# Start-up weight loading and splitting: staging buffer moved, the Q/K/V split cut into parts, the other weights split on GpSimd, first V evacuations shared, early VectorE work reordered

A Trainium2 kernel in raw Bass, reviewed for correctness before it was run.

## The reference

~~~python
import numpy as np
import jax
import jax.numpy as jnp
def _softmax(x, axis=-1):
    return jax.nn.softmax(x, axis=axis)
def _gelu(x):
    return jax.nn.gelu(x, approximate=True)
def _silu(x):
    return jax.nn.silu(x)
def _sigmoid(x):
    return jax.nn.sigmoid(x)
def _layernorm(x, axis=-1, eps=1e-05):
    m = jnp.mean(x, axis=axis, keepdims=True)
    v = jnp.var(x, axis=axis, keepdims=True)
    return (x - m) / jnp.sqrt(v + eps)
def _scatter_add(tgt, idx, src, axis=0):
    return tgt.at[idx].add(src)
def _segment_sum(src, seg, n):
    return jax.ops.segment_sum(src, seg, n)
kernel_name = 'mk_seq_postln_d1_jaxref_r8_594410'
def setup_inputs(seed: int=0):
    np.random.seed(seed)
    _w = jnp.asarray
    def _L0_attn_setup():
        import jax, jax.numpy as jnp
        import numpy as np
        B, T, D = (1, 256, 128)
        H, DH, DV, DF = (16, 64, 64, 512)
        EPS_LN = 1e-05
        EPS_DEN = 1e-06
        def _layernorm(x, g, b):
            m = jnp.mean(x, axis=-1, keepdims=True)
            v = jnp.mean((x - m) ** 2, axis=-1, keepdims=True)
            return (x - m) / jnp.sqrt(v + EPS_LN) * g + b
        def _phi(x):
            return jax.nn.elu(x) + 1.0
        def _linear_attention(x, Wq, Wk, Wv, Wo):
            b, t, d = x.shape
            Q = _phi((x @ Wq).reshape(b, t, H, DH)).transpose(0, 2, 1, 3)
            K = _phi((x @ Wk).reshape(b, t, H, DH)).transpose(0, 2, 1, 3)
            V = (x @ Wv).reshape(b, t, H, DV).transpose(0, 2, 1, 3)
            KV = jnp.einsum('bhti,bhtj->bhtij', K, V)
            S = jnp.cumsum(KV, axis=2)
            z = jnp.cumsum(K, axis=2)
            num = jnp.einsum('bhti,bhtij->bhtj', Q, S)
            den = jnp.maximum(jnp.einsum('bhti,bhti->bht', Q, z), EPS_DEN)[..., None]
            out = (num / den).transpose(0, 2, 1, 3).reshape(b, t, H * DV)
            return out @ Wo
        key = jax.random.key(seed)
        ks = jax.random.split(key, 8)
        s = 0.02
        return {'x': jax.random.normal(ks[0], (B, T, D), dtype=jnp.float32), 'ln1_g': jnp.ones((D,), jnp.float32), 'ln1_b': jnp.zeros((D,), jnp.float32), 'Wq': jax.random.normal(ks[1], (D, H * DH), jnp.float32) * s, 'Wk': jax.random.normal(ks[2], (D, H * DH), jnp.float32) * s, 'Wv': jax.random.normal(ks[3], (D, H * DV), jnp.float32) * s, 'Wo': jax.random.normal(ks[4], (H * DV, D), jnp.float32) * s, 'ln2_g': jnp.ones((D,), jnp.float32), 'ln2_b': jnp.zeros((D,), jnp.float32), 'Wf1': jax.random.normal(ks[5], (D, DF), jnp.float32) * s, 'Wf2': jax.random.normal(ks[6], (DF, D), jnp.float32) * s}
    _L0_attn_in = _L0_attn_setup()
    def _L0_ffn_setup():
        import jax, jax.numpy as jnp
        import numpy as np
        B, S, H, F, E, K = (4, 256, 128, 512, 8, 2)
        key = jax.random.key(seed)
        ks = jax.random.split(key, 4)
        sc = lambda d: 1.0 / np.sqrt(d)
        return {'x': jax.random.normal(ks[0], (B, S, H), jnp.float32), 'gate_w': jax.random.normal(ks[1], (H, E), jnp.float32) * sc(H), 'gate_b': jnp.zeros((E,), jnp.float32), 'w1': jax.random.normal(ks[2], (E, H, F), jnp.float32) * sc(H), 'b1': jnp.zeros((E, F), jnp.float32), 'w2': jax.random.normal(ks[3], (E, F, H), jnp.float32) * sc(F), 'b2': jnp.zeros((E, H), jnp.float32)}
    _L0_ffn_in = _L0_ffn_setup()
    _d = {'L0_attn_x': _L0_attn_in['x'], 'L0_attn_ln1_g': _L0_attn_in['ln1_g'], 'L0_attn_ln1_b': _L0_attn_in['ln1_b'], 'L0_attn_Wq': _L0_attn_in['Wq'], 'L0_attn_Wk': _L0_attn_in['Wk'], 'L0_attn_Wv': _L0_attn_in['Wv'], 'L0_attn_Wo': _L0_attn_in['Wo'], 'L0_attn_ln2_g': _L0_attn_in['ln2_g'], 'L0_attn_ln2_b': _L0_attn_in['ln2_b'], 'L0_attn_Wf1': _L0_attn_in['Wf1'], 'L0_attn_Wf2': _L0_attn_in['Wf2'], 'L0_ffn_gate_w': _L0_ffn_in['gate_w'], 'L0_ffn_gate_b': _L0_ffn_in['gate_b'], 'L0_ffn_w1': _L0_ffn_in['w1'], 'L0_ffn_b1': _L0_ffn_in['b1'], 'L0_ffn_w2': _L0_ffn_in['w2'], 'L0_ffn_b2': _L0_ffn_in['b2']}
    _x0 = _d['L0_attn_x']
    _d['L0_attn_x'] = jax.random.normal(jax.random.fold_in(jax.random.key(seed), 1), (8, 512, 128), dtype=_x0.dtype)
    del _x0
    return _d
def reference(L0_attn_x, L0_attn_ln1_g, L0_attn_ln1_b, L0_attn_Wq, L0_attn_Wk, L0_attn_Wv, L0_attn_Wo, L0_attn_ln2_g, L0_attn_ln2_b, L0_attn_Wf1, L0_attn_Wf2, L0_ffn_gate_w, L0_ffn_gate_b, L0_ffn_w1, L0_ffn_b1, L0_ffn_w2, L0_ffn_b2):
    def _L0_attn_ref(x, ln1_g, ln1_b, Wq, Wk, Wv, Wo, ln2_g, ln2_b, Wf1, Wf2):
        import jax, jax.numpy as jnp
        import numpy as np
        B, T, D = (1, 256, 128)
        H, DH, DV, DF = (16, 64, 64, 512)
        EPS_LN = 1e-05
        EPS_DEN = 1e-06
        def _layernorm(x, g, b):
            m = jnp.mean(x, axis=-1, keepdims=True)
            v = jnp.mean((x - m) ** 2, axis=-1, keepdims=True)
            return (x - m) / jnp.sqrt(v + EPS_LN) * g + b
        def _phi(x):
            return jax.nn.elu(x) + 1.0
        def _linear_attention(x, Wq, Wk, Wv, Wo):
            b, t, d = x.shape
            Q = _phi((x @ Wq).reshape(b, t, H, DH)).transpose(0, 2, 1, 3)
            K = _phi((x @ Wk).reshape(b, t, H, DH)).transpose(0, 2, 1, 3)
            V = (x @ Wv).reshape(b, t, H, DV).transpose(0, 2, 1, 3)
            KV = jnp.einsum('bhti,bhtj->bhtij', K, V)
            S = jnp.cumsum(KV, axis=2)
            z = jnp.cumsum(K, axis=2)
            num = jnp.einsum('bhti,bhtij->bhtj', Q, S)
            den = jnp.maximum(jnp.einsum('bhti,bhti->bht', Q, z), EPS_DEN)[..., None]
            out = (num / den).transpose(0, 2, 1, 3).reshape(b, t, H * DV)
            return out @ Wo
        x = x + _linear_attention(_layernorm(x, ln1_g, ln1_b), Wq, Wk, Wv, Wo)
        h = _layernorm(x, ln2_g, ln2_b)
        x = x + jax.nn.gelu(h @ Wf1, approximate=False) @ Wf2
        return x
    def _L0_ffn_ref(x, gate_w, gate_b, w1, b1, w2, b2):
        import jax, jax.numpy as jnp
        import numpy as np
        B, S, H, F, E, K = (4, 256, 128, 512, 8, 2)
        Bb, Ss, Hh = x.shape
        xf = x.reshape(-1, Hh)
        gate = jax.nn.softmax(xf @ gate_w + gate_b)
        topv, topi = jax.lax.top_k(gate, K)
        topv = topv / topv.sum(-1, keepdims=True)
        combine = (jax.nn.one_hot(topi, gate.shape[-1], dtype=xf.dtype) * topv[..., None]).sum(1)
        def body(acc, p):
            w1e, b1e, w2e, b2e, ce = p
            h = jax.nn.relu(xf @ w1e + b1e)
            y = h @ w2e + b2e
            return (acc + y * ce[:, None], None)
        acc0 = jnp.zeros_like(xf)
        out, _ = jax.lax.scan(body, acc0, (w1, b1, w2, b2, combine.T))
        return out.reshape(Bb, Ss, Hh)
    x = L0_attn_x
    x = _layernorm(x + _L0_attn_ref(x, L0_attn_ln1_g, L0_attn_ln1_b, L0_attn_Wq, L0_attn_Wk, L0_attn_Wv, L0_attn_Wo, L0_attn_ln2_g, L0_attn_ln2_b, L0_attn_Wf1, L0_attn_Wf2), axis=-1)
    x = _layernorm(x + _L0_ffn_ref(x, L0_ffn_gate_w, L0_ffn_gate_b, L0_ffn_w1, L0_ffn_b1, L0_ffn_w2, L0_ffn_b2), axis=-1)
    return x
_drawn_inputs = setup_inputs
def setup_inputs(seed=0):
    import zlib
    import numpy as np
    out = dict(_drawn_inputs(seed))
    spreads = {'L0_attn_ln1_g': (1.0, 0.6),
     'L0_attn_ln1_b': (0.0, 0.317),
     'L0_attn_ln2_g': (1.0, 0.587),
     'L0_attn_ln2_b': (0.0, 0.351),
     'L0_ffn_gate_b': (0.0, 0.1),
     'L0_ffn_b1': (0.0, 0.1),
     'L0_ffn_b2': (0.0, 0.1)}
    factors = {'L0_attn_Wq': 66.408, 'L0_attn_Wk': 22.733}
    for name, (base, spread) in spreads.items():
        noise = np.random.default_rng([zlib.crc32(name.encode()), seed]).standard_normal(out[name].shape)
        drawn = base * np.exp(spread * noise) if base else spread * noise
        out[name] = jnp.asarray(drawn.astype(out[name].dtype))
    for name, factor in factors.items():
        out[name] = (out[name] * factor).astype(out[name].dtype)
    return out
~~~

## The kernel before

This version passed the check below.

Parts that the change does not touch are left out, as marked.

~~~python
from contextlib import ExitStack
import concourse.bass as bass
from concourse import mybir
F32 = mybir.dt.float32
F32R = mybir.dt.float32r
BF16 = mybir.dt.bfloat16
U32 = mybir.dt.uint32
I32 = mybir.dt.int32
ALU = mybir.AluOpType
ACT = mybir.ActivationFunctionType
AX = mybir.AxisListType
P = 128
B, T, D = 8, 512, 128
CH = T // P
H, DH = 16, 64
PAIRS = H // 2
DV1 = DH + 1
NF = 4
F = NF * P
E = 8
TOKENS = B * T
EPS_LN = 1e-5
EPS_DEN = 1e-6
WIDE = 2 * P
REGION = TOKENS + WIDE
PAIR_ROWS = 2 * TOKENS
ROW = 132
TILES = 39
RING = 8
YRING = 4
EARLY = 16
DUMMY = TILES - PAIR_ROWS // WIDE
PAD_DEST = PAIR_ROWS
DUMMY_DEST = PAD_DEST + E * WIDE
WORK = 19
RESULTS = DUMMY_DEST + E * WIDE
TWO_ROWS = 2 * T * (B - 2)
SETTLED = TWO_ROWS // WIDE + E - 1
BESIDE = 3
UNITS = [(b, 0, CH) for b in range(B - 2)] + [(b, c, CH // 2) for b in (B - 2, B - 1) for c in (0, CH // 2)]
def build(nc, x_d, ln1_g, ln1_b, wq_d, wk_d, wv_d, wo_d, ln2_g, ln2_b, wf1_d, wf2_d,
          gate_w, gate_b, w1_d, b1_d, w2_d, b2_d, out_d):
    rows_d = nc.dram_tensor("routed_rows", (E * REGION + DUMMY * WIDE, ROW), F32, kind="Internal").ap()
    res_d = nc.dram_tensor("expert_results", (RESULTS, D), F32, kind="Internal").ap()
    x3_d = nc.dram_tensor("moe_input", (TOKENS, D), F32, kind="Internal").ap()
    with ExitStack() as ctx:
        def sb(name, shape, dt=F32):
            return ctx.enter_context(nc.sbuf_tensor(name, shape, dt))
        def sem(name):
            return ctx.enter_context(nc.semaphore(name))
# ... lines 51 to 61 left out
        b2_rows = stage[:, :, :].rearrange("p a f -> p (a f)")
        ident = sb("ident", [P, P])
        causal = sb("causal", [P, P])
        before = sb("before", [P, P], BF16)
        ones_b = sb("ones_b", [P, P], BF16)
        cols = sb("cols", [P, 4])
        neg_half = sb("neg_half", [P, CH])
        iota_e = sb("iota_e", [P, E])
        gw = sb("gw", [P, E])
        gb = sb("gb", [P, E])
        v_aug = sb("v_aug", [P, CH * H * DV1])
        va = v_aug[:, :].rearrange("p (c h j) -> p c h j", c=CH, h=H)
        hT = [[sb(f"hT{n}_{k}", [P, T], F32R) for k in ("hi", "lo")] for n in range(2)]
        h2T = [sb(f"h2T_{k}", [P, T], F32R) for k in ("hi", "lo")]
        gT = [sb(f"gT_{k}", [P, NF, T], F32R) for k in ("hi", "lo")]
        oT = [sb(f"oT_{k}", [P, T], F32R) for k in ("hi", "lo")]
        state = sb("state", [P, CH - 1, DV1])
        routed = sb("routed", [P, CH, 2, ROW])
        work = sb("work", [P, WORK * T])
        spot = [0]
        def take(n, back=None):
            if back is not None:
                spot[0] = back
            a = spot[0]
            spot[0] += n
# ... lines 87 to 115 left out
        MS = TOKENS // WIDE
        gt32 = take(E * MS).rearrange("p (e m) -> p e m", e=E)
        REST = TILES - EARLY
# ... lines 119 to 178 left out
        u_rs = sb("u_rs", [P, len(UNITS), CH])
        u_nmr = sb("u_nmr", [P, len(UNITS), CH])
        def ps(name, n):
            return ctx.enter_context(nc.psum_tensor(name, [P, n * 512], F32))
        bkA, bkB, bkC = (ps(n, 1)[:, :] for n in ("bank_q", "bank_k", "bank_u"))
        sc_banks = ps("banks_sc", 2)[:, :]
        o_banks = ps("banks_o", 2)[:, :]
        bkY = ps("bank_y", 1)[:, :]
        bkE, bkF = sc_banks[:, 0:512], sc_banks[:, 512:1024]
        bkG, bkH = o_banks[:, 0:512], o_banks[:, 512:1024]
        bank = [bkA, bkB, bkC, bkE, bkF, bkG, bkH, bkY]
        ld_stage = [sem(f"ld_stage{n}") for n in range(2)]
        ld_wq, ld_wk, ld_wvo, ld_small, ld_w2_b1, ld_b2 = (
            sem(n) for n in ("ld_wq", "ld_wk", "ld_wvo", "ld_small", "ld_w2_b1", "ld_b2"))
        ld_xln, ld_xres = sem("ld_xln"), sem("ld_xres")
        cst, cst_dve, whi, wlo, w1hi, w1lo = (sem(n) for n in ("cst", "cst_dve", "whi", "wlo", "w1hi", "w1lo"))
        q_mm, k_mm, v_mm, sc_mm, kt_mm, u_mm, o_mm, ot_mm, wo_mm = (
            sem(n) for n in ("q_mm", "k_mm", "v_mm", "sc_mm", "kt_mm", "u_mm", "o_mm", "ot_mm", "wo_mm"))
        q_relu, q_exp, k_relu, k_exp, v_sb, kt_sb, ot_hi, yT_sb = (
            sem(n) for n in ("q_relu", "q_exp", "k_relu", "k_exp", "v_sb", "kt_sb", "ot_hi", "yT_sb"))
        q_phi, k_phi, a_msk, s_part, s_sb, o_den, o_sb, ot_lo = (
            sem(n) for n in ("q_phi", "k_phi", "a_msk", "s_part", "s_sb", "o_den", "o_sb", "ot_lo"))
        ln_st, ln_mv, ln_ve, ln_r, ln_x = ([sem(f"{a}{n}") for n in range(3)]
                                           for a in ("ln_st", "ln_mv", "ln_ve", "ln_r", "ln_x"))
        f1_mm, yt_mm, h2_mm, ff1_mm, ff2_mm, y2_mm, x3_mm, gate_mm, rank_mm = (
            sem(n) for n in ("f1_mm", "yt_mm", "h2_mm", "ff1_mm", "ff2_mm", "y2_mm", "x3_mm", "gate_mm", "rank_mm"))
# ... lines 205 to 222 left out
        CST_ALL = 14
        PLAN_EARLY = 17
        PLAN_CLASSES = PLAN_EARLY + 5
        PLAN_DONE = PLAN_CLASSES + 18
        HALF = NF // 2
        TP_STEPS = 4
        RK_STEPS = 5
        def applied(u):
            return sum(n for _, _, n in UNITS[:u])
        def apart(eng):
            eng.wait_ge(nh_set, 1)
        block = ctx.enter_context(nc.Block())
        @block.sync
        def _(sp):
            sp.dma_start(xln, x_of(0)).then_inc(ld_xln, 16)
            sp.dma_start(v_aug[:, 0:1024], wq_d).then_inc(ld_wq, 16)
            sp.dma_start(v_aug[:, 1024:2048], wk_d).then_inc(ld_wk, 16)
            sp.dma_start(stage[:, 0, :], wf1_d).then_inc(ld_stage[0], 16)
            sp.dma_start(stage[:, 1, :].rearrange("p (t n) -> p t n", t=NF),
                         wf2_d.rearrange("(t p) n -> p t n", p=P)).then_inc(ld_stage[1], 16)
            def load_xln(b):
                sp.wait_ge(f1_mm, b)
                sp.dma_start(xln, x_of(b)).then_inc(ld_xln, 16)
            def sequence(b):
                if b > 0:
                    sp.wait_ge(xx_sb, b)
                    sp.dma_start(xres, x_of(b)).then_inc(ld_xres, 16)
                if b + 2 < B:
                    load_xln(b + 2)
                if b + 2 < E:
                    sp.wait_ge(w1lo, b + 1)
                    sp.dma_start(stage[:, b % 2, :], w1_d[b + 2]).then_inc(ld_stage[b % 2], 16)
                if b > 0:
                    store_x3(b - 1)
            def store_x3(b):
                sp.wait_ge(ln_x[2], b + 1)
                sp.dma_start(x3_d[bass.ds(b * T, T), :].rearrange("(c p) d -> p c d", p=P),
                             routed[:, :, 0, 0:D]).then_inc(x3_st, 16)
            load_xln(1)
            sp.dma_start(xres, x_of(0)).then_inc(ld_xres, 16)
            sp.wait_ge(wlo, 6)
            for e in range(2):
                sp.dma_start(stage[:, e, :], w1_d[e]).then_inc(ld_stage[e], 16)
            sp.dma_start(w2[:, :].rearrange("p (e t n) -> p e t n", e=E, t=NF),
                         w2_d.rearrange("e (t p) n -> p e t n", p=P)).then_inc(ld_w2_b1, 16)
            sp.dma_start(b1_cols[:, :].rearrange("p (e f) -> p e f", e=E),
                         b1_d.rearrange("e (f p) -> p e f", p=P), allow_slow_non_contiguous=True).then_inc(ld_w2_b1, 16)
            for b in range(B):
                sequence(b)
            def load_tile(t):
                n = t % RING
                at = sp.value_load(tile_r[0:1, t:t + 1], min_val=0, max_val=E * REGION + (DUMMY - 1) * WIDE)
                if t >= RING:
                    sp.wait_ge(res_st[n], 32 * (t // RING))
                sp.dma_start(xg[n], rows_d[bass.ds(at, WIDE), :].rearrange("(p k) w -> p k w", k=2)
                             ).then_inc(ld_xg[n], 16)
            sp.wait_ge(w1lo, E)
            sp.dma_start(b2_rows, b2_d.rearrange("e f -> (e f)").partition_broadcast(P)).then_inc(ld_b2, 16)
            sp.wait_ge(plan, PLAN_EARLY)
            sp.wait_ge(sct, 16 * 2 * CH * (B - 2))
            sp.wait_ge(k_phi, PAIRS * B)
            for t in range(EARLY):
                load_tile(t)
# ... lines 286 to 310 left out
            for n in range(RING):
                sp.wait_ge(res_st[n], 32 * len(range(n, TILES, RING)))
            for u in range(B - 2, len(UNITS)):
                load_unit(u)
            for u in range(1, len(UNITS)):
                store_unit(u)
            sp.wait_ge(out_st, 16 * len(UNITS))
        @block.tensor
        def _(pe):
            def split3(out, w, wcols, m, mcols, first=True, last=True):
                pe.matmul(out, w[0][:, wcols], m[0][:, mcols], start=first, stop=False)
                pe.matmul(out, w[1][:, wcols], m[0][:, mcols], start=False, stop=False)
# ... lines 323 to 325 left out
            ALLT = slice(0, T)
            def turn(out, src):
                for c in range(CH):
                    mm = pe.transpose(out[:, blk(c)], src(c), ident[:, :])
                return mm
            def q_proj(par, p):
                split3(bkA[:, :], wq, blk(p), hT[par], ALLT).then_inc(q_mm, 1)
            def k_proj(par, p):
                split3(bkB[:, :], wk, blk(p), hT[par], ALLT).then_inc(k_mm, 1)
            def v_proj(par, half, c, bk=bkE):
                h, out = hT[par], bk[:, :]
                pe.matmul(out, h[0][:, blk(c)], wv[0][:, blk(half, 512)], start=True, stop=False)
                pe.matmul(out, h[1][:, blk(c)], wv[0][:, blk(half, 512)], start=False, stop=False)
                pe.matmul(out, h[0][:, blk(c)], wv[1][:, blk(half, 512)], start=False, stop=True).then_inc(v_mm, 1)
            def front_t(b):
                pe.wait_ge(ln_x[0], b + 1)
# ... lines 342 to 345 left out
            def wo_acc(g):
                p = g % PAIRS
                pe.wait_ge(ot_lo, g + 1)
                if p == 0 and g > 0:
                    pe.wait_ge(yT_sb, g // PAIRS)
                split3(bkY[:, :], wo, blk(p), oT, ALLT, first=(p == 0), last=(p == PAIRS - 1)).then_inc(wo_mm, 1)
            def y_t(b, out):
                pe.wait_ge(yT_sb, b + 1)
# ... lines 354 to 357 left out
            def ffn1(b, f, out):
                if f == 0:
                    pe.wait_ge(h2_lo, b + 1)
                split3(out[:, :], wf1, blk(f), h2T, ALLT).then_inc(ff1_mm, 1)
            def ffn2(b, out):
                for f in range(NF):
# ... lines 364 to 389 left out
            HEADS = [slice(h * DH, (h + 1) * DH) for h in range(2)]
            def columns(g):
                b, p = g // PAIRS, g % PAIRS
                pe.wait_ge(kt_sb, g + 1)
                pe.wait_ge(v_sb, 2 * CH * b + (CH if p < PAIRS // 2 else 2 * CH))
                for c in range(CH - 1):
                    for h, hs in enumerate(HEADS):
# ... lines 397 to 422 left out
            def keys_t(g):
                turn(bkC, lambda c: kT[g % 2][:, blk(c)]).then_inc(kt_mm, 1)
            def a_free(g):
                pe.wait_ge(q_phi, min(g + 2, B * PAIRS))
            def b_free(g):
                pe.wait_ge(k_phi, min(g + 2, B * PAIRS))
            def step(b, p):
                g = b * PAIRS + p
# ... lines 431 to 437 left out
                pe.wait_ge(k_phi, g + 1)
                pe.wait_ge(v_sb, min(CH + g, 2 * CH * B))
                if g > 1:
                    pe.wait_ge(ot_lo, g - 1)
# ... lines 442 to 450 left out
                        y2_t(b - 1, bkB)
                    if p == 6:
                        x3_t(b - 1, bkB)
                if p == 1 and g > 1:
                    wo_acc(g - 2)
                if nxt:
                    a_read = {2: [(x1_sb, b)], 5: [(y2_sb, b)], 7: [(lg_sb, b)]}.get(p, [])
                    if p == 0 and b > 1:
                        a_read = [(cnt_sb, b)]
                    for what, count in a_read:
                        if not first:
                            pe.wait_ge(what, count)
                    q_proj(npar, np_)
                if p in (5, 6):
                    wo_acc(g - 2)
                if nxt:
                    if p == 3 and not last:
                        pe.wait_ge(h32_sb, b + 2)
                    b_read = {5: [(s3_sb, b)], 6: [(x3T_sb, b)]}.get(p, [])
                    for what, count in b_read:
                        if not first:
                            pe.wait_ge(what, count)
                    k_proj(npar, np_)
                if g > 1 and p not in (1, 5, 6):
                    wo_acc(g - 2)
                if p == 3:
                    if not first:
                        pe.wait_ge(h232_sb, b)
                    keys_t(g)
                pe.wait_ge(a_msk, g + 1)
                if p < CH:
                    v_proj(b % 2, 1, p)
                elif not last:
                    pe.wait_ge(h_lo, b + 2)
                    v_proj(1 - b % 2, 0, p - CH)
                if g > 0:
                    otr(g - 1)
                if not first:
                    if p == 1:
                        a_free(g)
                        y_t(b - 1, bkA)
                    if p == 3:
                        a_free(g)
                        ffn1(b - 1, 0, bkA)
                        b_free(g)
                        ffn1(b - 1, 1, bkB)
                        pe.wait_ge(v_sb, CH + g + 1)
                        ffn1(b - 1, 2, bkE)
                        pe.wait_ge(ot_lo, g)
# ... lines 500 to 515 left out
            pe.wait_ge(h_lo, 1)
            pe.wait_ge(wlo, 1)
            q_proj(0, 0)
            pe.wait_ge(wlo, 2)
            k_proj(0, 0)
            pe.wait_ge(wlo, 3)
            for c in range(CH):
                v_proj(0, 0, c, (bkC, bkE, bkF, bkG)[c])
            pe.wait_ge(v_sb, CH)
            for b in range(B):
                for p in range(PAIRS):
                    step(b, p)
            X, L, Y, R, S = bank[0], bank[2:4], bank[5:7], bank[1], bank[7]
# ... lines 529 to 548 left out
            def layer2(t):
# ... lines 550 to 558 left out
                if t + 1 not in (EARLY, TILES):
                    e[t + 1] = expert(t + 1)
            def unit_sum(u, bk):
                b, c, n = UNITS[u]
                rows = z[b][:, c:c + n, :, :]
# ... lines 564 to 566 left out
                pe.matmul(out, ident[:, :], rows[:, :, 1, :], start=False, stop=False)
                pe.matmul(out, ident[:, :], xc[:, b, c:c + n, :], start=False, stop=True).then_inc(c_mm, 1)
            b = B - 1
            def ffn1_three():
# ... lines 571 to 590 left out
            rows_t(1)
            pe.wait_ge(ld_w2_b1, 32)
            pe.wait_ge(w1lo, E)
            layer1(0)
# ... lines 595 to 658 left out
        def _(act):
            def copy(out, src):
                return act.activation(out, src, ACT.Copy)
            def y_copy(b):
                act.wait_ge(wo_mm, PAIRS * (b + 1))
                copy(colT, bkY[:, :]).then_inc(yT_sb, 1)
            def front_scale(b, reuse):
                act.wait_ge(f1_mm, b + 1)
                if reuse:
                    act.wait_ge(h_lo, b)
                act.activation(h32, bkB[:, :], ACT.Identity, bias=cols[:, 1:2], scale=cols[:, 0:1]).then_inc(h32_sb, 1)
            def front_high(b, par):
                act.wait_ge(h32_sb, b + 1)
                copy(hT[par][0][:, :], h32).then_inc(h_hi, 1)
            def scale2(b, src):
                act.wait_ge(h2_mm, b + 1)
                act.activation(h232, src[:, :], ACT.Identity, bias=cols[:, 3:4], scale=cols[:, 2:3]).then_inc(h232_sb, 1)
            def h2_copy(b):
                act.wait_ge(h232_sb, b + 1)
                copy(h2T[0][:, :], h232).then_inc(h2_hi, 1)
            def gelus(b, fs, banks):
                for f in fs:
                    act.wait_ge(ff1_mm, b * NF + f + 1)
                    act.activation(g32[f], banks[f][:, :], ACT.Gelu).then_inc(gelu_sb, 1)
            def exp_table():
                act.activation(probe[:, 1:2], probe[:, 0:1], ACT.Exp)
            def y2_copy(b, src):
                act.wait_ge(ff2_mm, b + 1)
                copy(colT, src[:, :]).then_inc(y2_sb, 1)
            def x3_copy(b, src):
                act.wait_ge(x3_mm, b + 1)
                copy(colT, src[:, :]).then_inc(x3T_sb, 1)
            def gate_exp(b):
                act.wait_ge(lg_st, 2 * (b + 1))
                act.activation(pe_[:, :, :], lg[:, :, :], ACT.Exp).then_inc(ex_sb, 1)
            def ot_high(g):
                act.wait_ge(ot_mm, g + 1)
                copy(oT[0][:, :], bkF[:, :]).then_inc(ot_hi, 1)
            def ktok_copy(g):
                act.wait_ge(kt_mm, g + 1)
                copy(ktok, bkC[:, :].rearrange("p (c d) -> p c d", c=CH)).then_inc(kt_sb, 1)
            def w1_high(e):
                act.wait_ge(ld_stage[e % 2], 16 * (e // 2 + 2))
                copy(w1[0][:, e * F:(e + 1) * F], stage[:, e % 2, :]).then_inc(w1hi, 1)
            def q_exps(g):
                act.wait_ge(q_mm, g + 1)
# ... lines 705 to 707 left out
            def k_exps(g):
# ... lines 709 to 711 left out
                act.activation(e_k, e_k, ACT.Exp, scale=-1.0).then_inc(k_exp, 1)
            def v_copy(n, half, c, bk=bkE):
                act.wait_ge(v_mm, n)
                copy(va[:, c, half * 8:(half + 1) * 8, 0:DH],
                     bk[:, :].rearrange("p (h j) -> p h j", h=8)).then_inc(v_sb, 1)
            def step(b, p):
                g = b * PAIRS + p
# ... lines 719 to 743 left out
                if nxt:
                    k_exps(g + 1)
                if p < CH:
                    v_copy(g + CH + 1, 1, p)
                elif not last:
                    v_copy(g + CH + 1, 0, p - CH)
                if g > 0:
                    ot_high(g - 1)
                if p == 2:
                    w1_high(b)
                if p == 3:
                    ktok_copy(g)
            act.dma_start(cols[:, 0:1], ln1_g.rearrange("(p o) -> p o", o=1)).then_inc(ld_small, 16)
            act.dma_start(cols[:, 1:2], ln1_b.rearrange("(p o) -> p o", o=1)).then_inc(ld_small, 16)
            act.dma_start(cols[:, 2:3], ln2_g.rearrange("(p o) -> p o", o=1)).then_inc(ld_small, 16)
            act.dma_start(cols[:, 3:4], ln2_b.rearrange("(p o) -> p o", o=1)).then_inc(ld_small, 16)
            act.dma_start(gw[:], gate_w).then_inc(ld_small, 16)
            act.dma_start(gb[:], gate_b.partition_broadcast(P)).then_inc(ld_small, 16)
            act.dma_start(v_aug[:, 2048:3072], wv_d).then_inc(ld_wvo, 16)
            act.dma_start(v_aug[:, 3072:4096].rearrange("p (t n) -> p t n", t=PAIRS),
                          wo_d.rearrange("(t p) n -> p t n", p=P)).then_inc(ld_wvo, 16)
            for n, w in enumerate((wq, wk, wv, wo)):
                act.wait_ge(*((ld_wq, 16), (ld_wk, 16), (ld_wvo, 32), (ld_wvo, 32))[n])
                copy(w[0][:, :], v_aug[:, n * 1024:(n + 1) * 1024]).then_inc(whi, 1)
                if n == 0:
                    act.wait_ge(ld_small, 16 * 6)
                    front_scale(0, False)
                    front_high(0, 0)
            for n, w in enumerate((wf1, wf2)):
                act.wait_ge(ld_stage[n], 16)
                copy(w[0][:, :], stage[:, n, :]).then_inc(whi, 1)
            q_exps(0)
            k_exps(0)
            act.wait_ge(cst_dve, 1)
            for c in range(CH):
                v_copy(c + 1, 0, c, (bkC, bkE, bkF, bkG)[c])
            for b in range(B):
                for p in range(PAIRS):
                    step(b, p)
            X, L, R, S = bank[0], bank[2:4], bank[1], bank[7]
            b = B - 1
            def expert(t):
                return act.value_load(tile_e[0:1, t:t + 1], min_val=0, max_val=E - 1)
            def rows_hi(t):
                if t >= 2:
                    act.wait_ge(l1_mm, NF * (t - 1))
                act.wait_ge(xt_mm, t + 1)
                copy(xT[t % 2][0][:, :], X[:, 0:WIDE]).then_inc(xt_hi, 1)
            def hidden_relu(t):
                act.wait_ge(l1_mm, NF * t + HALF)
# ... lines 794 to 797 left out
            def w1_stage(t):
                if t >= 2:
                    act.wait_ge(l1_mm, NF * (t - 1))
                copy(w1_now[t % 2][1][:, :], w1[1][:, bass.ds(e[t] * F, F)]).then_inc(w1_now_lo, 1)
                if t + 1 not in (EARLY, TILES):
                    e[t + 1] = expert(t + 1)
# ... lines 804 to 814 left out
            def apply(u, cs, rows):
                b, c0, n = UNITS[u]
                act.wait_ge(c_r, 2 * u + 2)
                for c in cs:
                    act.activation(xc[:, b, c0 + c, :], rows[:, c, :], ACT.Identity, bias=u_nmr[:, u, c:c + 1],
                                   scale=u_rs[:, u, c:c + 1]).then_inc(c_out, 1)
            def apply_bank(u, bk):
                n = UNITS[u][2]
                apply(u, range(n), bk[:, 0:n * P].rearrange("p (c d) -> p c d", c=n))
# ... lines 824 to 833 left out
            rows_hi(1)
            act.wait_ge(ld_w2_b1, 32)
            hidden_relu(0)
            w1_stage(2)
# ... lines 838 to 916 left out
        def _(dve):
            def f32(ap):
                return ap.bitcast(F32)
            def low(out, whole, high):
                return dve.tensor_tensor(out, whole, f32(high), ALU.subtract)
            def ln_stats(k, src, i):
                for c in range(CH):
                    ins = dve.bn_stats(stats[k][:, c, :], src[:, c, :])
# ... lines 925 to 947 left out
            def residual1(b, src):
                dve.wait_ge(yt_mm, b + 1)
                dve.wait_ge(ld_xres, 16 * (b + 1))
                dve.tensor_tensor(x1, bank_chunks(src), xres, ALU.add).then_inc(x1_sb, 1)
            def stats1(b):
                dve.wait_ge(x1_sb, b + 1)
# ... lines 954 to 957 left out
            def low2(b):
                dve.wait_ge(h2_hi, b + 1)
                dve.wait_ge(h232_sb, b + 1)
                low(h2T[1][:, :], h232, h2T[0][:, :]).then_inc(h2_lo, 1)
            def g_high(b, fs):
                for f in fs:
                    dve.wait_ge(gelu_sb, b * NF + f + 1)
                    dve.tensor_copy(gT[0][:, f, :], g32[f]).then_inc(g_hi, 1)
            def residual2(b, src):
                dve.wait_ge(y2_mm, b + 1)
                dve.tensor_tensor(xx1, bank_chunks(src), xx1, ALU.add).then_inc(s3_sb, 1)
            def stats2(b):
                dve.wait_ge(s3_sb, b + 1)
                ln_stats(2, xx1, b)
            def norm3(b):
                ln_apply(2, lambda c: routed[:, c, 0, 0:D], xx1, b)
            def logits(b, src):
                dve.wait_ge(gate_mm, b + 1)
                dve.tensor_tensor(lg[:, :, :], src[:, 0:CH * E].rearrange("p (c e) -> p c e", c=CH),
# ... lines 977 to 981 left out
                dve.tensor_tensor(lg[:, :, :], lg[:, :, :], lmax[:, :].unsqueeze(2).broadcast_to([P, CH, E]),
                                  ALU.subtract).then_inc(lg_st, 1)
            def top2(b):
                apart(dve)
# ... lines 986 to 1004 left out
                dve.tensor_tensor(chosen[:, :, :], onehot[:, 0, :, :], onehot[:, 1, :, :], ALU.add).then_inc(tp, 1)
            def place(b, src):
                dve.wait_ge(rank_mm, b + 1)
                dve.tensor_tensor(rank[:, :, :], src[:, 0:CH * E].rearrange("p (c e) -> p c e", c=CH),
                                  base[:, :].unsqueeze(1).broadcast_to([P, CH, E]), ALU.add).then_inc(rk, 1)
                dve.tensor_copy(routed[:, :, :, D].bitcast(U32), dest[:, :, :]).then_inc(rk, 1)
                dve.wait_ge(rk, RK_STEPS * b + 1)
                dve.tensor_tensor(base[:, :], src[:, CH * E:(CH + 1) * E], base[:, :], ALU.add).then_inc(cnt_sb, 1)
                dve.tensor_tensor(prod[:, :, :, :], onehot[:, :, :, :],
                                  rank[:, :, :].unsqueeze(1).broadcast_to([P, 2, CH, E]), ALU.mult).then_inc(rk, 1)
# ... lines 1015 to 1028 left out
            def ot_low(g):
                dve.wait_ge(ot_hi, g + 1)
                low(oT[1][:, :], bkF[:, :], oT[0][:, :]).then_inc(ot_lo, 1)
            def mask(g):
                dve.wait_ge(sc_mm, g + 1)
                dve.tensor_tensor(am_all, sc_banks.rearrange("p (x s) -> p x s", s=P),
                                  causal[:, :].unsqueeze(1).broadcast_to([P, 2 * CH, P]), ALU.mult).then_inc(a_msk, 1)
            def normalise(g):
# ... lines 1037 to 1039 left out
                den4 = den[:, :].rearrange("p (h c) -> p h c", h=2)
                dve.tensor_scalar(den4, o4[:, :, :, DH], EPS_DEN, None, ALU.max).then_inc(o_den, 1)
                dve.wait_ge(o_den, 2 * g + 1)
                dve.reciprocal(rden[:, :], den[:, :]).then_inc(o_den, 1)
                dve.wait_ge(o_den, 2 * g + 2)
                dve.tensor_tensor(on.rearrange("p c (h j) -> p h c j", h=2), o4[:, :, :, 0:DH],
                                  rden[:, :].rearrange("p (h c) -> p h c", h=2).unsqueeze(3).broadcast_to(
                                      [P, 2, CH, DH]), ALU.mult).then_inc(o_sb, 1)
            def states(g):
                dve.wait_ge(u_mm, g + 1)
# ... lines 1050 to 1058 left out
                ins.then_inc(s_sb, 1)
            def w1_low(e):
                dve.wait_ge(w1hi, e + 1)
                low(w1[1][:, e * F:(e + 1) * F], stage[:, e % 2, :], w1[0][:, e * F:(e + 1) * F]).then_inc(w1lo, 1)
            def step(b, p):
                g = b * PAIRS + p
# ... lines 1065 to 1084 left out
                    normalise(g - 1)
                mask(g)
                if not first:
                    if p == 5:
                        residual2(b - 1, bkB)
                        stats2(b - 1)
                    if p == 7:
                        top2(b - 1)
                    if p == 2:
                        stats1(b - 1)
                    if p == 4:
                        g_high(b - 1, (2, 3))
                if p == 1 and not last:
                    front_apply(b + 1)
                if nxt:
                    q_phis(g + 1, (g + 1) % 2)
                if p == 3 and not first:
                    low2(b - 1)
                if nxt:
                    k_phis(g + 1, (g + 1) % 2)
                if p == 3 and not last:
                    front_low(b + 1, 1 - b % 2)
                if p == 3:
                    ot_low(g - 1)
                if p == 4:
                    w1_low(b)
                    if b + 2 < B:
                        front_stats(b + 2)
                if p == 0 and first:
                    front_stats(1)
                if p == 4 and last:
                    plan_early()
            planned = [0]
            def then(ins):
                planned[0] += 1
                ins.then_inc(plan, 1)
                dve.wait_ge(plan, planned[0])
            def tiles_by_expert(rows, out):
                then(dve.tensor_tensor(gt32[:, :, :], rows[:, :].unsqueeze(2).broadcast_to([P, E, MS]),
                                       m32[:, :].unsqueeze(1).broadcast_to([P, E, MS]), ALU.is_gt))
                then(dve.tensor_reduce(out, gt32[:, :, :], AX.X, ALU.add))
            def experts_of(lt, n, upto, weight):
# ... lines 1127 to 1166 left out
                then(dve.tensor_tensor(nt2[:, E:2 * E], nt[:, :], start[:, E:2 * E], ALU.subtract))
                then(dve.tensor_tensor_scan(ntc2[:, :], one_e[:, :], nt2[:, :], 0.0, ALU.mult, ALU.add))
                then(dve.tensor_tensor(step2[:, :], nt2[:, :], step2[:, :], ALU.subtract))
            def fill_padding():
                then(dve.tensor_copy(pads[:, :, :, D].bitcast(U32), padf[:, 0:E, :]))
            def plan_padding():
                then(dve.tensor_scalar(padi[:, :], base[:, :], pcol[:, 0:1], None, ALU.add))
                assert planned[0] == PLAN_DONE, planned
            dve.memset(start[:, 2 * E:2 * E + 1], 0.0)
            dve.memset(probe[:, :], 0.0)
            dve.memset(neg_half[:, :], -0.5).then_inc(nh_set, 1)
            dve.memset(den[:, :], 1.0).then_inc(cnt_sb, 1)
            front_stats(0)
            front_apply(0)
            for n, w in enumerate((wq, wk)):
                dve.wait_ge(whi, n + 1)
                low(w[1][:, :], v_aug[:, n * 1024:(n + 1) * 1024], w[0][:, :]).then_inc(wlo, 1)
                if n == 0:
                    front_low(0, 0)
            dve.wait_ge(cst, CST_ALL)
            dve.tensor_scalar(base[:, :], iota_e[:, :], float(REGION), None, ALU.mult)
            for n, w in ((2, wv), (3, wo)):
                dve.wait_ge(whi, n + 1)
                low(w[1][:, :], v_aug[:, n * 1024:(n + 1) * 1024], w[0][:, :]).then_inc(wlo, 1)
            dve.wait_ge(wlo, 4)
            dve.memset(va[:, :, :, DH:DV1], 1.0).then_inc(cst_dve, 1)
            q_phis(0, 0)
            k_phis(0, 0)
            for n, w in enumerate((wf1, wf2)):
                dve.wait_ge(whi, n + 5)
                low(w[1][:, :], stage[:, n, :], w[0][:, :]).then_inc(wlo, 1)
            dve.wait_ge(dmy_st, 16)
            for b in range(B):
                for p in range(PAIRS):
                    step(b, p)
            X, L, Y, R, S = bank[0], bank[2:4], bank[5:7], bank[1], bank[7]
            b = B - 1
            def expert(t):
                return dve.value_load(tile_e[0:1, t:t + 1], min_val=0, max_val=E - 1)
            def rows_lo(t):
                dve.wait_ge(xt_hi, t + 1)
                low(xT[t % 2][1][:, :], X[:, 0:WIDE], xT[t % 2][0][:, :]).then_inc(xt_lo, 1)
            def w1_stage(t):
                if t >= 2:
# ... lines 1211 to 1230 left out
            def g_parts(f):
                dve.wait_ge(gelu_sb, b * NF + f + 1)
                dve.tensor_copy(gT[0][:, f, :], g32[f]).then_inc(g_hi, 1)
                dve.wait_ge(g_hi, b * NF + f + 1)
                low(gT[1][:, f, :], g32[f], gT[0][:, f, :]).then_inc(g_lo, 1)
            def residual2_tail():
                residual2(b, S)
# ... lines 1238 to 1254 left out
            def stats_rows(u):
                dve.wait_ge(c_sb, u + 1)
                unit_stats(u, xc[:, u, :, :])
            def stats_bank(u, bk):
                n = UNITS[u][2]
                dve.wait_ge(c_mm, u - BESIDE + 1)
# ... lines 1261 to 1272 left out
            rows_lo(1)
            dve.wait_ge(ld_w2_b1, 32)
            hidden_relu(0)
            w1_stage(2)
            rows_lo(2)
            residual1_tail()
            hidden_relu(1)
            dve.wait_ge(ld_b2, 16)
            bias2(0)
            w1_stage(3)
# ... lines 1283 to 1363 left out
        def _(pool):
# ... lines 1365 to 1422 left out
            then(pool.iota(pcol[:, :], [[0, 1]], base=0, channel_multiplier=1, **fl), False)
            then(pool.iota(padf[:, :, :], [[WIDE, 2 * E], [1, 2]], base=PAD_DEST, channel_multiplier=2, **fl), False)
            then(pool.memset(one_e[:, :], 1.0), False)
            then(pool.memset(routed[:, :, :, D + 2:ROW], 0.0), False)
            pool.wait_ge(cst, n[0])
            assert n[0] == CST_ALL
            pool.memset(pads[:, :, :, :], 0.0).then_inc(pads_dmy, 1)
            pool.wait_ge(pads_dmy, 1)
            pool.tensor_copy(pads[:, :, :, D].bitcast(U32), padf[:, E:2 * E, :]).then_inc(pads_dmy, 1)
            pool.wait_ge(pads_dmy, 2)
            pool.dma_start(rows_d[E * REGION:E * REGION + DUMMY * WIDE, :].rearrange("(e p k) w -> p e k w", p=P, k=2),
                           pads[:, 0:DUMMY, :, :]).then_inc(dmy_st, 16)
            def sequence(b):
                def paced(c):
                    if b > 1:
                        pool.wait_ge(sc_mm, b * PAIRS + c + 1)
                        scatter_chunk(b - 2, c)
                paced(0)
                paced(1)
                if b > 0:
                    rstds(1, b - 1)
                    twice(b - 1)
                paced(2)
                paced(3)
                if b > 0:
                    g_low(b - 1, range(NF))
                else:
                    rstds(0, 1)
                if b + 2 < B:
                    rstds(0, b + 2)
                if b > 0:
                    routed_free(b - 1)
                    rstds(2, b - 1)
                    duplicate(b - 1)
            for b in range(B):
                sequence(b)
            def store(t):
                n = t % RING
                apart(pool)
                pool.wait_ge(yw_sb, t + 1)
                for k in range(2):
# ... lines 1464 to 1501 left out
_INS = ["L0_attn_x", "L0_attn_ln1_g", "L0_attn_ln1_b", "L0_attn_Wq", "L0_attn_Wk", "L0_attn_Wv", "L0_attn_Wo",
        "L0_attn_ln2_g", "L0_attn_ln2_b", "L0_attn_Wf1", "L0_attn_Wf2", "L0_ffn_gate_w", "L0_ffn_gate_b",
        "L0_ffn_w1", "L0_ffn_b1", "L0_ffn_w2", "L0_ffn_b2"]
def kernel(**inputs):
# ... lines 1506 to 1510 left out
    for name in _INS:
        a = np.ascontiguousarray(inputs[name])
        arrays[f"in_{name}"] = a
        args.append(nc.dram_tensor(f"in_{name}", a.shape, mybir.dt.from_np(a.dtype), kind="ExternalInput").ap())
    args.append(nc.dram_tensor("out", (B, T, D), F32, kind="ExternalOutput").ap())
# ... lines 1516 to 1519 left out
~~~

## The change

The change shortens the kernel's start. The Q, K, V and O weights are staged in the still unused `w2` buffer instead of `v_aug`. Only the columns that the first projections need are split into high and low parts at first, and the rest follow while the first head pair runs. The split of `Wo`, `Wf1` and `Wf2` moves to the idle GpSimd engine. VectorE takes two of the first four V evacuations, and a few pieces of its work in the first sequence move earlier in their step or to the next one.

~~~diff
--- before.py
+++ after.py
@@ -70,8 +70,10 @@
         gw = sb("gw", [P, E])
         gb = sb("gb", [P, E])
         v_aug = sb("v_aug", [P, CH * H * DV1])
         va = v_aug[:, :].rearrange("p (c h j) -> p c h j", c=CH, h=H)
+        w_in = [w2[:, n * 1024:(n + 1) * 1024] for n in range(4)]
+        PARTS = [(0, 0, P), (1, 0, P), (2, 0, 512), (0, P, 1024), (1, P, 1024), (2, 512, 1024)]
         hT = [[sb(f"hT{n}_{k}", [P, T], F32R) for k in ("hi", "lo")] for n in range(2)]
         h2T = [sb(f"h2T_{k}", [P, T], F32R) for k in ("hi", "lo")]
         gT = [sb(f"gT_{k}", [P, NF, T], F32R) for k in ("hi", "lo")]
         oT = [sb(f"oT_{k}", [P, T], F32R) for k in ("hi", "lo")]
@@ -187,10 +189,11 @@
         bkE, bkF = sc_banks[:, 0:512], sc_banks[:, 512:1024]
         bkG, bkH = o_banks[:, 0:512], o_banks[:, 512:1024]
         bank = [bkA, bkB, bkC, bkE, bkF, bkG, bkH, bkY]
         ld_stage = [sem(f"ld_stage{n}") for n in range(2)]
-        ld_wq, ld_wk, ld_wvo, ld_small, ld_w2_b1, ld_b2 = (
-            sem(n) for n in ("ld_wq", "ld_wk", "ld_wvo", "ld_small", "ld_w2_b1", "ld_b2"))
+        ld_wq, ld_wk, ld_wv, ld_wo, ld_cols, ld_gate, ld_w2_b1, ld_b2 = (
+            sem(n) for n in ("ld_wq", "ld_wk", "ld_wv", "ld_wo", "ld_cols", "ld_gate", "ld_w2_b1", "ld_b2"))
+        wof_hi, wof_lo = sem("wof_hi"), sem("wof_lo")
         ld_xln, ld_xres = sem("ld_xln"), sem("ld_xres")
         cst, cst_dve, whi, wlo, w1hi, w1lo = (sem(n) for n in ("cst", "cst_dve", "whi", "wlo", "w1hi", "w1lo"))
         q_mm, k_mm, v_mm, sc_mm, kt_mm, u_mm, o_mm, ot_mm, wo_mm = (
             sem(n) for n in ("q_mm", "k_mm", "v_mm", "sc_mm", "kt_mm", "u_mm", "o_mm", "ot_mm", "wo_mm"))
@@ -234,10 +237,10 @@
         block = ctx.enter_context(nc.Block())
         @block.sync
         def _(sp):
             sp.dma_start(xln, x_of(0)).then_inc(ld_xln, 16)
-            sp.dma_start(v_aug[:, 0:1024], wq_d).then_inc(ld_wq, 16)
-            sp.dma_start(v_aug[:, 1024:2048], wk_d).then_inc(ld_wk, 16)
+            sp.dma_start(w_in[0], wq_d).then_inc(ld_wq, 16)
+            sp.dma_start(w_in[1], wk_d).then_inc(ld_wk, 16)
             sp.dma_start(stage[:, 0, :], wf1_d).then_inc(ld_stage[0], 16)
             sp.dma_start(stage[:, 1, :].rearrange("p (t n) -> p t n", t=NF),
                          wf2_d.rearrange("(t p) n -> p t n", p=P)).then_inc(ld_stage[1], 16)
             def load_xln(b):
@@ -259,11 +262,12 @@
                 sp.dma_start(x3_d[bass.ds(b * T, T), :].rearrange("(c p) d -> p c d", p=P),
                              routed[:, :, 0, 0:D]).then_inc(x3_st, 16)
             load_xln(1)
             sp.dma_start(xres, x_of(0)).then_inc(ld_xres, 16)
-            sp.wait_ge(wlo, 6)
+            sp.wait_ge(wof_lo, 3)
             for e in range(2):
                 sp.dma_start(stage[:, e, :], w1_d[e]).then_inc(ld_stage[e], 16)
+            sp.wait_ge(wlo, len(PARTS))
             sp.dma_start(w2[:, :].rearrange("p (e t n) -> p e t n", e=E, t=NF),
                          w2_d.rearrange("e (t p) n -> p e t n", p=P)).then_inc(ld_w2_b1, 16)
             sp.dma_start(b1_cols[:, :].rearrange("p (e f) -> p e f", e=E),
                          b1_d.rearrange("e (f p) -> p e f", p=P), allow_slow_non_contiguous=True).then_inc(ld_w2_b1, 16)
@@ -459,8 +463,10 @@
                         a_read = [(cnt_sb, b)]
                     for what, count in a_read:
                         if not first:
                             pe.wait_ge(what, count)
+                    if g == 0:
+                        pe.wait_ge(wlo, 5)
                     q_proj(npar, np_)
                 if p in (5, 6):
                     wo_acc(g - 2)
                 if nxt:
@@ -470,15 +476,19 @@
                     for what, count in b_read:
                         if not first:
                             pe.wait_ge(what, count)
                     k_proj(npar, np_)
+                if g == 2:
+                    pe.wait_ge(wof_lo, 1)
                 if g > 1 and p not in (1, 5, 6):
                     wo_acc(g - 2)
                 if p == 3:
                     if not first:
                         pe.wait_ge(h232_sb, b)
                     keys_t(g)
                 pe.wait_ge(a_msk, g + 1)
+                if g == 0:
+                    pe.wait_ge(wlo, 6)
                 if p < CH:
                     v_proj(b % 2, 1, p)
                 elif not last:
                     pe.wait_ge(h_lo, b + 2)
@@ -752,32 +762,38 @@
                 if p == 2:
                     w1_high(b)
                 if p == 3:
                     ktok_copy(g)
-            act.dma_start(cols[:, 0:1], ln1_g.rearrange("(p o) -> p o", o=1)).then_inc(ld_small, 16)
-            act.dma_start(cols[:, 1:2], ln1_b.rearrange("(p o) -> p o", o=1)).then_inc(ld_small, 16)
-            act.dma_start(cols[:, 2:3], ln2_g.rearrange("(p o) -> p o", o=1)).then_inc(ld_small, 16)
-            act.dma_start(cols[:, 3:4], ln2_b.rearrange("(p o) -> p o", o=1)).then_inc(ld_small, 16)
-            act.dma_start(gw[:], gate_w).then_inc(ld_small, 16)
-            act.dma_start(gb[:], gate_b.partition_broadcast(P)).then_inc(ld_small, 16)
-            act.dma_start(v_aug[:, 2048:3072], wv_d).then_inc(ld_wvo, 16)
-            act.dma_start(v_aug[:, 3072:4096].rearrange("p (t n) -> p t n", t=PAIRS),
-                          wo_d.rearrange("(t p) n -> p t n", p=P)).then_inc(ld_wvo, 16)
-            for n, w in enumerate((wq, wk, wv, wo)):
-                act.wait_ge(*((ld_wq, 16), (ld_wk, 16), (ld_wvo, 32), (ld_wvo, 32))[n])
-                copy(w[0][:, :], v_aug[:, n * 1024:(n + 1) * 1024]).then_inc(whi, 1)
-                if n == 0:
-                    act.wait_ge(ld_small, 16 * 6)
-                    front_scale(0, False)
-                    front_high(0, 0)
-            for n, w in enumerate((wf1, wf2)):
-                act.wait_ge(ld_stage[n], 16)
-                copy(w[0][:, :], stage[:, n, :]).then_inc(whi, 1)
+            act.dma_start(cols[:, 0:1], ln1_g.rearrange("(p o) -> p o", o=1)).then_inc(ld_cols, 16)
+            act.dma_start(cols[:, 1:2], ln1_b.rearrange("(p o) -> p o", o=1)).then_inc(ld_cols, 16)
+            act.dma_start(w_in[2], wv_d).then_inc(ld_wv, 16)
+            act.dma_start(cols[:, 2:3], ln2_g.rearrange("(p o) -> p o", o=1)).then_inc(ld_gate, 16)
+            act.dma_start(cols[:, 3:4], ln2_b.rearrange("(p o) -> p o", o=1)).then_inc(ld_gate, 16)
+            act.dma_start(w_in[3].rearrange("p (t n) -> p t n", t=PAIRS),
+                          wo_d.rearrange("(t p) n -> p t n", p=P)).then_inc(ld_wo, 16)
+            act.dma_start(gw[:], gate_w).then_inc(ld_gate, 16)
+            act.dma_start(gb[:], gate_b.partition_broadcast(P)).then_inc(ld_gate, 16)
+            def part_high(n):
+                m, a, z_ = PARTS[n]
+                copy((wq, wk, wv)[m][0][:, a:z_], w_in[m][:, a:z_]).then_inc(whi, 1)
+            act.wait_ge(ld_wq, 16)
+            part_high(0)
+            act.wait_ge(ld_wk, 16)
+            part_high(1)
+            act.wait_ge(ld_wv, 16)
+            part_high(2)
+            act.wait_ge(ld_cols, 16 * 2)
+            front_scale(0, False)
+            front_high(0, 0)
+            part_high(3)
             q_exps(0)
             k_exps(0)
+            part_high(4)
+            part_high(5)
             act.wait_ge(cst_dve, 1)
-            for c in range(CH):
+            for c in (2, 3):
                 v_copy(c + 1, 0, c, (bkC, bkE, bkF, bkG)[c])
+            act.wait_ge(ld_gate, 16 * 4)
             for b in range(B):
                 for p in range(PAIRS):
                     step(b, p)
             X, L, R, S = bank[0], bank[2:4], bank[1], bank[7]
@@ -1093,8 +1109,14 @@
                     if p == 2:
                         stats1(b - 1)
                     if p == 4:
                         g_high(b - 1, (2, 3))
+                if p == 0 and first:
+                    front_stats(1)
+                if p == 4 and first:
+                    w1_low(b)
+                if p == 5 and first:
+                    front_stats(2)
                 if p == 1 and not last:
                     front_apply(b + 1)
                 if nxt:
                     q_phis(g + 1, (g + 1) % 2)
@@ -1105,14 +1127,12 @@
                 if p == 3 and not last:
                     front_low(b + 1, 1 - b % 2)
                 if p == 3:
                     ot_low(g - 1)
-                if p == 4:
+                if p == 4 and not first:
                     w1_low(b)
                     if b + 2 < B:
                         front_stats(b + 2)
-                if p == 0 and first:
-                    front_stats(1)
                 if p == 4 and last:
                     plan_early()
             planned = [0]
             def then(ins):
@@ -1175,27 +1195,31 @@
             dve.memset(start[:, 2 * E:2 * E + 1], 0.0)
             dve.memset(probe[:, :], 0.0)
             dve.memset(neg_half[:, :], -0.5).then_inc(nh_set, 1)
             dve.memset(den[:, :], 1.0).then_inc(cnt_sb, 1)
+            dve.memset(va[:, :, :, DH:DV1], 1.0).then_inc(cst_dve, 1)
+            def part_low(n):
+                m, a, z_ = PARTS[n]
+                dve.wait_ge(whi, n + 1)
+                w = (wq, wk, wv)[m]
+                low(w[1][:, a:z_], w_in[m][:, a:z_], w[0][:, a:z_]).then_inc(wlo, 1)
+            def v_first(c, bk):
+                dve.wait_ge(v_mm, c + 1)
+                dve.tensor_copy(va[:, c, 0:8, 0:DH], bk[:, :].rearrange("p (h j) -> p h j", h=8)).then_inc(v_sb, 1)
             front_stats(0)
             front_apply(0)
-            for n, w in enumerate((wq, wk)):
-                dve.wait_ge(whi, n + 1)
-                low(w[1][:, :], v_aug[:, n * 1024:(n + 1) * 1024], w[0][:, :]).then_inc(wlo, 1)
-                if n == 0:
-                    front_low(0, 0)
+            for n in range(3):
+                part_low(n)
+            front_low(0, 0)
+            part_low(3)
             dve.wait_ge(cst, CST_ALL)
             dve.tensor_scalar(base[:, :], iota_e[:, :], float(REGION), None, ALU.mult)
-            for n, w in ((2, wv), (3, wo)):
-                dve.wait_ge(whi, n + 1)
-                low(w[1][:, :], v_aug[:, n * 1024:(n + 1) * 1024], w[0][:, :]).then_inc(wlo, 1)
-            dve.wait_ge(wlo, 4)
-            dve.memset(va[:, :, :, DH:DV1], 1.0).then_inc(cst_dve, 1)
             q_phis(0, 0)
+            v_first(0, bkC)
             k_phis(0, 0)
-            for n, w in enumerate((wf1, wf2)):
-                dve.wait_ge(whi, n + 5)
-                low(w[1][:, :], stage[:, n, :], w[0][:, :]).then_inc(wlo, 1)
+            v_first(1, bkE)
+            part_low(4)
+            part_low(5)
             dve.wait_ge(dmy_st, 16)
             for b in range(B):
                 for p in range(PAIRS):
                     step(b, p)
@@ -1431,8 +1455,16 @@
             pool.tensor_copy(pads[:, :, :, D].bitcast(U32), padf[:, E:2 * E, :]).then_inc(pads_dmy, 1)
             pool.wait_ge(pads_dmy, 2)
             pool.dma_start(rows_d[E * REGION:E * REGION + DUMMY * WIDE, :].rearrange("(e p k) w -> p e k w", p=P, k=2),
                            pads[:, 0:DUMMY, :, :]).then_inc(dmy_st, 16)
+            def split_rest(n, w, src):
+                pool.tensor_copy(w[0][:, :], src).then_inc(wof_hi, 1)
+                pool.wait_ge(wof_hi, n + 1)
+                pool.tensor_tensor(w[1][:, :], src, w[0][:, :].bitcast(F32), ALU.subtract).then_inc(wof_lo, 1)
+            pool.wait_ge(ld_wo, 16)
+            split_rest(0, wo, w_in[3])
+            pool.wait_ge(ld_stage[0], 16)
+            split_rest(1, wf1, stage[:, 0, :])
             def sequence(b):
                 def paced(c):
                     if b > 1:
                         pool.wait_ge(sc_mm, b * PAIRS + c + 1)
@@ -1447,8 +1479,10 @@
                 if b > 0:
                     g_low(b - 1, range(NF))
                 else:
                     rstds(0, 1)
+                    pool.wait_ge(ld_stage[1], 16)
+                    split_rest(2, wf2, stage[:, 1, :])
                 if b + 2 < B:
                     rstds(0, b + 2)
                 if b > 0:
                     routed_free(b - 1)
~~~

## The check

The check is the build for the chip, then a run in the instruction-level simulator with its race detector on. The run must end, and the outputs must be finite and agree with the reference within bounds. The ways it can end:

A. it passes
B. a data race: two accesses to the same memory (SBUF, PSUM or DRAM) that nothing orders, a PSUM bank conflict among them
C. a semaphore race: a wait that different increments can meet, or an increment or clear that is not ordered with a wait and can change what the wait sees
D. deadlock or hang: instructions wait on each other for ever, whether the build finds the cycle, the simulator stops, or the run times out
E. NaN or inf turns up in an output or on the way
F. wrong values: finite, but they differ from the reference by more than the check allows
G. a read of memory that was never written or still holds another tile's data, or an access out of bounds
H. the build refuses the kernel: no space, an operand or instruction that the hardware rules do not allow, or a check of the builder such as low-precision accumulation
I. the chip stops the program with an error

## The review, before the run

**Staging in `w2`.** The buffer holds E·NF·P = 4096 columns, so four slices of 1024 fit exactly. It is next written by the `w2_d` load, which SP issues after `sp.wait_ge(wof_lo, 3)` and `sp.wait_ge(wlo, len(PARTS))`.
- Slices 0 to 2 are read by ScalarE in `part_high` and by VectorE in `part_low`. Each `part_low(n)` waits for `whi` n+1, so `wlo` = 6 closes both readers.
- Slice 3 is read only by GpSimd, and `wof_lo` ≥ 1 closes it.

**Counts on `whi` and `wlo`.** ScalarE runs parts 0, 1, 2, 3, 4, 5 and VectorE runs the same order, so n+1 names the right part.
- Tensor engine at the start: `wlo` 1 covers wq 0:128, 2 covers wk 0:128, 3 covers wv 0:512. These are the columns that `q_proj(0,0)`, `k_proj(0,0)` and `v_proj(0,0,c)` read.
- At g = 0, `wlo` ≥ 5 stands before the projections of pair 1 (parts 3 and 4), and `wlo` ≥ 6 before `v_proj(0,1,0)` (part 5).
- Writes to columns 128:1024 during reads of 0:128 touch disjoint bytes.

**`stage` and `ld_stage`.** GpSimd waits for 16 on each semaphore. The second increments come from `w1_d[0]` and `w1_d[1]`, issued only after `wof_lo` ≥ 3, so neither wait is ambiguous. `w1_high(0)` still needs 32, which is correct.

**`Wo`, `Wf1`, `Wf2` to the tensor engine.** This place deserves the least trust, because only `Wo` has a direct wait (`if g == 2: pe.wait_ge(wof_lo, 1)`).
- The first `wo_acc(0)` is at g = 2, directly after that wait. The p == 1 branch excludes g = 1.
- `ffn1(0, …)` first runs in `step(1, 3)` and waits for `h2_lo`. That follows ScalarE's `scale2(0)`, which follows `w1_high(0)` in `step(0, 2)`. `w1_high(0)` needs `ld_stage[0]` = 32, a load that SP issued after `wof_lo` ≥ 3.
- A second chain runs through `rstds(0, 2)`, `front_apply(2)` and `low2(0)`. Both feed-forward weights are ordered.

**Deadlock.** `wof_lo` = 3 needs `rstds(0, 1)`, hence `front_stats(1)` in VectorE's `step(0, 0)`, hence `xln(1)`. SP issues `load_xln(1)` before it waits for `wof_lo`. ScalarE's `step(0, 2)` waits on this chain, and nothing in the chain waits on that step.
- `w1_low(0)` at p = 4 needs only ScalarE's `step(0, 2)`. `front_stats(2)` at p = 5 needs `f1_mm` = 2, from the front transpose that must precede the `h32_sb` wait at p = 3.
- VectorE's start order: `v_first(0)` sits between `q_phis(0,0)` and `k_phis(0,0)`. It needs `v_mm` ≥ 1, and the tensor engine reaches that with `wlo` ≥ 3 and no wait for either phi.
- The `dmy_st` DMA is issued before GpSimd's first new wait.

**First V evacuation.** VectorE drains bkC and bkE, ScalarE bkF and bkG, four different banks. `v_sb` gets 2 + 2 increments. The first wait is ≥ 4, so it needs all four whichever engine is first. ScalarE's next `v_copy` waits for `v_mm` ≥ 5, which follows that wait.
- The ones column of `va` is set early, and VectorE's later `wlo` increments carry it. It shares no bytes with the 0:DH writes.

**Small loads.** `ld_cols` takes two loads and is waited at 32. `ld_gate` takes four and is waited at 64 before the steps. The users of `cols[:, 2:4]`, `gw` and `gb` all run later and are ordered through ScalarE.

**Step changes.** `w1_low` runs once per b. `front_stats(2)` runs once, at p = 5, and GpSimd waits for it by count.

**Numerics and legality.** `split_rest` does the same round and subtract, into the same float32r tensors. GpSimd only touches SBUF, as the Trainium skill's "GPSIMD Engine Reference" requires. Its `tensor_tensor` waits on `wof_hi` for the copy. A small doubt is whether the GpSimd copy rounds to float32r as ScalarE does. Four more semaphores net is a small addition against the 256 on the core in the Trainium skill's overview, of which some are reserved.

Chances: A 82, B 6, C 2, D 3, E 0.5, F 3, G 1, H 2, I 0.5.

Forecast: A

## The result

The version passed the check. It also gave the right result on a Trainium2 chip.

## Which parts matter

Each of these was run through the same check:

- the change without its part at lines 238 to 266 (from `sp.dma_start(v_aug[:, 0:1024], wq_d).then_inc(ld_wq, 16)`) of the kernel before: failed with a data race ("RaceCondition: Single-core race (core 0) / WRITE(v_aug) without proper synchronization with prior op WRITE(v_aug) which is DVE instruction #5, but this WRITE is only synchronized with DVE instructions through #0. The current op is SDMA packets on HWDGE queue of SP (qSPDynamicHW) engines 0,1,2,3,4,5,6,7,8,9,10,11,12,13,14,15 (#1 on engine 0). / Prior Instruction I-12034 : DVE Memset out=[dt.float32@v_aug_set+64:[[4160, 128], [65, 64]]] mode=Const constant=1065353216  update:S[cst_dve]++1")
- the change without its part at lines 1179 to 1451 (from `front_stats(0)`) of the kernel before: read memory that it had not written, or went out of bounds ("RuntimeError: Attempt to read data for sbuf tensor v_aug (id: 36) accessed memory that's uninitialized")

## Why

The change holds because each reused region has a counter between its last reader and its next writer, and no weights are staged in the vacated `v_aug` any more. Two of its parts were shown by runs to be needed.

**`v_aug` and the early memset.** `dve.memset(va[:, :, :, DH:DV1], 1.0)` now runs among VectorE's first instructions. Before, it followed `dve.wait_ge(wlo, 4)`, after the last reader of the weights staged there. It can be early only because no DMA loads the weights into `v_aug` any more.

The run without the SP part (lines 238 to 266) shows this. The restored load into `v_aug` was "only synchronized with DVE instructions through #0" against the memset, reported as "DVE instruction #5". The ones reach the tensor engine through `act.wait_ge(cst_dve, 1)`, then ScalarE's two V copies, then `v_sb` ≥ 4, which cannot be met without those copies.

**Staging in `w2`.** Every reader must follow the move. With the part at lines 1179 to 1451 left out, the run stopped on a read of uninitialised `v_aug`. The restored `low(w[1][:, :], v_aug[:, n * 1024:(n + 1) * 1024], ...)` reads exactly that region, though the message does not name the reading instruction.

**`w2` and `stage` overwritten.** SP waits `wof_lo` ≥ 3 before the `w1_d` loads and then `wlo` ≥ 6 before the `w2_d` load.
- Three `split_rest` calls give `wof_lo` = 3, which ends GpSimd's reads of `w_in[3]` and `stage`.
- Six `part_low` calls give `wlo` = 6. Each one waits for `whi` n+1, so ScalarE's reads have ended too.

Dropping the `wof_lo` wait would let `w1_d[0]` land in `stage` with nothing ordering it after GpSimd's read of `wf1` (not run).

**Partial weights.** The opening projections read wq 0:128, wk 0:128 and wv 0:512, covered by `wlo` 1, 2 and 3. At g = 0 the waits for 5 and 6 precede the reads of parts 3, 4 and 5. On the printed lines only the read of part 4, by `k_proj` for pair 1, hangs on them: in VectorE's order `k_phis(0, 0)` already follows `part_low(3)` and `mask(0)` already follows `part_low(5)`, and the tensor engine waits `k_phi` ≥ 1 and `a_msk` ≥ 1 before the reads of parts 3 and 5 (no run drops either of these two waits for 5 and 6).

**`Wo`, `Wf1`, `Wf2`.** `pe.wait_ge(wof_lo, 1)` stands before `wo_acc(0)`. The other two have no direct wait. They are covered because `h2_lo` follows `w1_high(0)`, which needs `ld_stage[0]` = 32, a load issued after `wof_lo` ≥ 3. A later move of `w1_high` could cut that chain, and the review's second chain, through `rstds(0, 2)`, would still carry the order (not run).

**No cycle.** `split_rest(2, ...)` follows `rstds(0, 1)`, which needs `front_stats(1)` and hence `load_xln(1)`. In SP's code that load stands before the `wof_lo` wait.

**V evacuation.** VectorE reads bkC and bkE while ScalarE reads bkF and bkG. These are separate banks, and the counts add 2 + 2 to the awaited 4.

**Not settled.** No run removes the tensor-engine waits, the GpSimd waits or the step reordering one at a time, and several waits are on left-out lines. No timing is shown, so the gain in speed is not settled either.

## On a chip

The version gave the right result on a Trainium2 chip, so its values were right there. Speed is open: by the Trainium skill's "SBUF — State Buffer", a GpSimd instruction that reads SBUF and a VectorE instruction with two SBUF inputs contend for a shared port, and `split_rest` and `part_low` can overlap in that way. No timing is shown.

## The review in hindsight

The forecast of A was right. What decided it was following `w2` and `stage` to their next writers and counting: `wlo` = 6 and `wof_lo` = 3 before the reloads, 16 against 32 on `ld_stage`, and 2 + 2 on `v_sb`. The indirect cover for `Wf1` and `Wf2`, which it trusted least, was traced to a named chain.

Two points could be fuller. On the ones column it says that "VectorE's later `wlo` increments carry it". That cover rests on VectorE's instruction order; the chain from the memset's own increment is `cst_dve`, ScalarE's V copies and `v_sb`, and it could have been quoted too.

It also checked the new home of the staged weights but never said that leaving `v_aug` is what makes the early memset legal. The first left-out run shows that this dependency is real: the memset races with a load that still lands in `v_aug`.

The passing check and the right chip result show that the GpSimd split is accurate enough; whether its copy rounds to float32r exactly as ScalarE's does is not shown.

## What to carry to other kernels

When a staging area moves, check both ends. At the new place, find the last reader before the next write. At the old place, list every reader and every write that was held back only because the staging was there, since a memset moved early races with any load into the same bytes that nothing orders against it. When weights are split in parts or handed to another engine, match each consumer's columns to the counter value that covers them, and write down any cover that holds only through a chain of other engines.
